# A change to a kernel

A Trainium2 kernel in Tile for eight cores. Each change is traced through the code before it is run; then its result is given, and at the end why.

## The inputs

From the reference program:

~~~python
kernel_name = 'mk_seq_preln_d1_jaxref_r4_206d28'
~~~

The reference program's inputs, by name, type and shape, before any split over the cores:

~~~text
L0_attn_x: bfloat16 [8, 1024, 256]
L0_attn_Wqkv: bfloat16 [256, 768]
L0_attn_Wo: bfloat16 [256, 256]
L0_attn_bo: bfloat16 [256]
L0_ffn_cn_w1: bfloat16 [256, 256]
L0_ffn_cn_b1: bfloat16 [256]
L0_ffn_cn_w2: bfloat16 [256, 128]
L0_ffn_cn_b2: bfloat16 [128]
L0_ffn_cn_w3: bfloat16 [128, 64]
L0_ffn_cn_b3: bfloat16 [64]
L0_ffn_cn_w4: bfloat16 [64, 1]
L0_ffn_cn_b4: bfloat16 [1]
L0_ffn_gc_w1: bfloat16 [256, 128]
L0_ffn_gc_b1: bfloat16 [128]
L0_ffn_gc_w2: bfloat16 [128, 64]
L0_ffn_gc_b2: bfloat16 [64]
L0_ffn_gc_w3: bfloat16 [64, 1]
L0_ffn_gc_b3: bfloat16 [1]
L0_ffn_adaptive_range: bfloat16 [1]
~~~

## The kernel

This version passes the check below.

~~~python
from contextlib import ExitStack
import ml_dtypes
import numpy as np
from concourse import bass, mybir
from concourse.libnrt import get_dma_mask_from_physical, logical_to_physical_core_id, PhysicalAddress
BF = mybir.dt.bfloat16
F32 = mybir.dt.float32
ACT = mybir.ActivationFunctionType
ALU = mybir.AluOpType
T, C, H, D = 1024, 256, 16, 16
G = 4
EPS = 1e-5
def input_shard_spec():
    return {"L0_attn_x": (("core_a", "core_b", "hbm"), None, None)}
def _constants():
    half = D // 2
    inv = 1.0 / 10000.0 ** (np.arange(half, dtype=np.float64) / half)
    ang = np.arange(T, dtype=np.float64)[None, :] * inv[:, None]
    cos = np.repeat(np.cos(ang), 2, axis=0)
    sin = np.repeat(np.sin(ang), 2, axis=0)
    sin[0::2] *= -1.0
    trig = np.tile(np.concatenate([cos, sin], axis=0), (4, 1))
    bf = ml_dtypes.bfloat16
    return trig.astype(bf), np.eye(128).astype(bf)
def kernel(tc, ins, outs):
    nc = tc.nc
    out = outs[0]
    trig_np, eye_np = _constants()
    trig_d = nc.inline_tensor(trig_np, name="c_trig")
    eye_d = nc.inline_tensor(eye_np, name="c_eye")
    I = {k.replace("L0_", ""): v for k, v in ins.items()}
    with (
        tc.sbuf_pool(name="const", bufs=1) as cp,
        tc.sbuf_pool(name="work", bufs=3) as wp,
        tc.psum_pool(name="ps", bufs=1) as pp,
        ExitStack() as stack,
    ):
        sp = stack.enter_context(tc.psum_pool(name="scores", bufs=3))
        nc.scalar.preload_act_table_set("natural_log_exp_and_others")
        xv = I["attn_x"][0].rearrange("(t p) c -> p t c", p=128)
        x = cp.tile([128, 8, C], BF, name="x")
        nc.sync.dma_start(out=x[:, 0:4, :], in_=xv[:, 0:4, :])
        wqkv = cp.tile([128, 2, 768], BF, name="wqkv")
        nc.scalar.dma_start(out=wqkv[:], in_=I["attn_Wqkv"][:, :].rearrange("(k p) n -> p k n", p=128))
        eye = cp.tile([128, 128], BF, name="eye")
        nc.sync.dma_start(out=eye[:], in_=eye_d[:, :])
        trig = cp.tile([128, T], BF, name="trig")
        nc.scalar.dma_start(out=trig[:], in_=trig_d[:, :])
        nc.sync.dma_start(out=x[:, 4:8, :], in_=xv[:, 4:8, :])
        def load(key, shape, view):
            t = cp.tile(shape, BF, name="w_" + key)
            nc.sync.dma_start(out=t[:], in_=view)
            return t
        wo = load("wo", [128, 2, C], I["attn_Wo"][:, :].rearrange("(k p) n -> p k n", p=128))
        w1 = load("w1", [128, 2, C], I["ffn_cn_w1"][:, :].rearrange("(k p) n -> p k n", p=128))
        w2 = load("w2", [128, 2, 128], I["ffn_cn_w2"][:, :].rearrange("(k p) n -> p k n", p=128))
        w3 = load("w3", [128, 64], I["ffn_cn_w3"][:, :])
        w4 = cp.tile([128, 2], BF, name="w4")
        nc.gpsimd.memset(w4[:], 0.0)
        b3 = cp.tile([128, 1], BF, name="b3")
        for j in range(2):
            nc.sync.dma_start(out=w4[64 * j : 64 * j + 64, j : j + 1], in_=I["ffn_cn_w4"][:, :])
            nc.sync.dma_start(
                out=b3[64 * j : 64 * j + 64, :], in_=I["ffn_cn_b3"][:].rearrange("(p o) -> p o", o=1)
            )
        b1 = load("b1", [128, 2], I["ffn_cn_b1"][:].rearrange("(k p) -> p k", p=128))
        b2 = load("b2", [128, 1], I["ffn_cn_b2"][:].rearrange("(p o) -> p o", o=1))
        b4 = load("b4", [128, 1], I["ffn_cn_b4"][:].partition_broadcast(128))
        g1 = load("g1", [128, 2, 128], I["ffn_gc_w1"][:, :].rearrange("(k p) n -> p k n", p=128))
        g2 = load("g2", [128, 64], I["ffn_gc_w2"][:, :])
        g3 = load("g3", [64, 1], I["ffn_gc_w3"][:, :])
        gb1 = load("gb1", [128, 1], I["ffn_gc_b1"][:].rearrange("(p o) -> p o", o=1))
        gb2 = load("gb2", [64, 1], I["ffn_gc_b2"][:].rearrange("(p o) -> p o", o=1))
        gb3 = load("gb3", [128, 1], I["ffn_gc_b3"][:].partition_broadcast(128))
        ar = load("ar", [128, 1], I["ffn_adaptive_range"][:].partition_broadcast(128))
        bo = load("bo", [128, C], I["attn_bo"][:].partition_broadcast(128))
        wq = cp.tile([128, 2, H, 32], BF, name="wq")
        wk = cp.tile([128, 2, H, 32], BF, name="wk")
        V = cp.tile([128, 8, H, 32], BF, name="V")
        xn = cp.tile([128, 8, C], BF, name="xn")
        xnT = cp.tile([128, 2, T], BF, name="xnT")
        Qa = cp.tile([128, G, T], BF, name="Qa")
        Ka = cp.tile([128, G, T], BF, name="Ka")
        Kr = cp.tile([128, G, T], BF, name="Kr")
        On = cp.tile([128, 8, C], BF, name="On")
        recs = cp.tile([128, 8, H], F32, name="recs")
        OT = cp.tile([128, 2, T], BF, name="OT")
        xb = cp.tile([128, 8, C], F32, name="xb")
        x1 = cp.tile([128, 8, C], F32, name="x1")
        x0 = cp.tile([128, 8, C], BF, name="x0")
        x0T = cp.tile([128, 2, T], BF, name="x0T")
        j0 = cp.tile([128, 8, C], BF, name="j0")
        n0 = cp.tile([128, 8, C], BF, name="n0")
        AB = cp.tile([128, 8, 2 * C], BF, name="AB")
        warm = cp.tile([128, 512], BF, name="warm")
        one = cp.tile([128, 1], BF, name="one")
        nc.gpsimd.memset(one[:], 1.0)
        ones = cp.tile([128, 1], BF, name="ones")
        nc.gpsimd.memset(ones[:], 1.0 / T)
        eps = cp.tile([128, 1], F32, name="eps")
        nc.gpsimd.memset(eps[:], EPS)
        tri = cp.tile([128, 2, 128], BF, name="tri")
        nc.gpsimd.memset(tri[:], 1.0)
        nc.gpsimd.affine_select(
            tri[:], tri[:], pattern=[[0, 2], [1, 128]], compare_op=ALU.is_ge, fill=0.0, base=0, channel_multiplier=-1
        )
        vcopy = nc.vector.tensor_copy
        def ln_stats(src, t0, n):
            mv = wp.tile([128, n, 2], F32, name="bnmv", bufs=3)
            for i in range(n):
                st = wp.tile([128, 6], F32, name="bnst", bufs=3)
                nc.vector.bn_stats(st[:], src[:, t0 + i, :])
                nc.vector.bn_aggr(mv[:, i, :], st[:])
            return mv
        def ln_apply(src, dst, t0, n, mv):
            r = wp.tile([128, n], F32, name="rstd", bufs=3)
            nc.scalar.activation(r[:], mv[:, :, 1], ACT.Ln, bias=eps[:])
            nc.scalar.activation(r[:], r[:], ACT.Exp, scale=-0.5)
            for i in range(n):
                nc.vector.tensor_scalar(
                    dst[:, t0 + i, :], src[:, t0 + i, :], mv[:, i, 0:1], r[:, i : i + 1], ALU.subtract, ALU.mult
                )
        misc_from = [(pp, "misc", 1)]
        I32 = mybir.dt.int32
        def ln_newton(src, dst, t0, n, mv, between={}):
            u = wp.tile([128, n], F32, name="nv", bufs=3)
            nc.vector.tensor_scalar(u[:], mv[:, :, 1], EPS, 0.5, ALU.add, ALU.mult)
            y = wp.tile([128, n], F32, name="ny", bufs=3)
            nc.vector.tensor_scalar(y[:].bitcast(I32), u[:].bitcast(I32), 1, None, ALU.logical_shift_right)
            nc.vector.tensor_scalar(y[:].bitcast(I32), y[:].bitcast(I32), -1, 0x5F3759DF - (1 << 22), ALU.mult, ALU.add)
            t = wp.tile([128, n], F32, name="nt", bufs=3)
            for it in range(2):
                nc.vector.tensor_tensor(t[:], y[:], y[:], ALU.mult)
                if it + 1 in between:
                    between[it + 1]()
                nc.vector.tensor_tensor(t[:], t[:], u[:], ALU.mult)
                nc.vector.scalar_tensor_tensor(y[:], t[:], 1.5, y[:], ALU.subtract, ALU.mult)
            for i in range(n):
                nc.vector.tensor_scalar(
                    dst[:, t0 + i, :], src[:, t0 + i, :], mv[:, i, 0:1], y[:, i : i + 1], ALU.subtract, ALU.mult
                )
        def misc(shape, dt, name):
            pool, tag, bufs = misc_from[0]
            return pool.tile(shape, dt, name=name, tag=tag, bufs=bufs)
        def transposes(src, dstT, t0, n, eng):
            ps = misc([128, 2, n, 128], BF, "tp")
            for i in range(n):
                for k in range(2):
                    nc.tensor.transpose(ps[:, k, i, :], src[:, t0 + i, k * 128 : (k + 1) * 128], eye[:])
            eng(dstT[:, :, t0 * 128 : (t0 + n) * 128], ps[:].rearrange("p k a b -> p k (a b)"))
        def project(w, dst, g, qt, ps):
            sl = slice(qt * 512, (qt + 1) * 512)
            for k in range(2):
                nc.tensor.matmul(
                    ps, w[:, k, 4 * g : 4 * g + 4, :].rearrange("p h d -> p (h d)"), xnT[:, k, sl],
                    start=(k == 0), stop=(k == 1),
                )
            nc.vector.tensor_tensor(dst[:, g, sl], ps, trig[:, sl], ALU.mult)
        swap = [i ^ 16 for i in range(32)]
        def rotate_k(g, c0, w):
            ks = wp.tile([128, 512], BF, name="ks", bufs=2)
            nc.vector.stream_shuffle(ks[:, 0:w], Ka[:, g, c0 : c0 + w], mask=swap)
            nc.vector.tensor_tensor(Kr[:, g, c0 : c0 + w], Ka[:, g, c0 : c0 + w], ks[:, 0:w], ALU.add)
        def project_k(g, qt, ps):
            project(wk, Ka, g, qt, ps)
            rotate_k(g, qt * 512, 512)
        def values(t, n, ps, eng):
            for j in range(n):
                for k in range(2):
                    nc.tensor.matmul(
                        ps[:, j, :], xnT[:, k, (t + j) * 128 : (t + j + 1) * 128], wqkv[:, k, 512:768],
                        start=(k == 0), stop=(k == 1),
                    )
            eng(V[:, t : t + n, :, 0:16], ps.rearrange("p j (h d) -> p j h d", d=16))
        def f_q(g, qt):
            return lambda: project(wq, Qa, g, qt, misc([128, 512], F32, "qp")[:])
        def f_k(g, qt):
            return lambda: project_k(g, qt, misc([128, 512], F32, "kp")[:])
        def f_v(t):
            return lambda: values(t, 2, misc([128, 2, C], F32, "vp")[:], vcopy)
        def units(qt):
            d = 4 * qt
            u = [[(kb, 0, 512, 0)] for kb in range(d)]
            return u + [[(d, 0, 512, 0)], [(d + 1, 128, 384, 0), (d + 3, 384, 128, 384)], [(d + 2, 256, 256, 0)]]
        order = [(0, 0), (1, 0), (0, 1), (1, 1), (2, 0), (3, 0), (2, 1), (3, 1)]
        steps = [(g, qt, u, i) for g, qt in order for i, u in enumerate(units(qt))]
        Ps, Os, osbs = {}, {}, {}
        def scores(s, pair):
            g, qt, unit, _ = steps[s]
            S = sp.tile([128, 2, 512], F32, name="S", tag="S", bufs=3)
            P = wp.tile([128, 2, 512], BF, name="P", bufs=8)
            Ps[s, pair] = P
            for kb, c0, w, off in unit:
                for j in range(2):
                    r = 32 * (2 * pair + j)
                    nc.tensor.matmul(
                        S[:, j, off : off + w],
                        Kr[r : r + 32, g, kb * 128 : (kb + 1) * 128],
                        Qa[r : r + 32, g, qt * 512 + c0 : qt * 512 + 512],
                        start=True, stop=True, skip_group_check=True,
                    )
            width = sum(u[2] for u in unit)
            nc.scalar.activation(P[:, :, 0:width], S[:, :, 0:width], ACT.Exp, scale=D**-0.5)
            for kb, c0, w, off in unit:
                if kb >= 4 * qt and s >= len(steps) - 2:
                    blk = P[:, :, off : off + 128]
                    nc.vector.tensor_tensor(blk, blk, tri[:], ALU.mult)
                elif kb >= 4 * qt:
                    blk = P[:, :, off : off + 128]
                    nc.gpsimd.affine_select(
                        blk, blk, pattern=[[0, 2], [1, 128]], compare_op=ALU.is_ge, fill=0.0,
                        base=0, channel_multiplier=-1,
                    )
        def weighted(s):
            g, qt, unit, i = steps[s]
            if i == 0:
                Os[g, qt] = pp.tile([128, 512], F32, name="O", tag="O", bufs=1)
            O = Os[g, qt]
            n = len(units(qt))
            for kb, c0, w, off in unit:
                for pair in range(2):
                    P = Ps[s, pair]
                    for j in range(2):
                        h = 2 * pair + j
                        nc.tensor.matmul(
                            O[32 * h : 32 * h + 32, c0:512], V[:, kb, 4 * g + h, :], P[:, j, off : off + w],
                            start=(i == 0), stop=(i == n - 1), skip_group_check=True,
                            tile_position=(0, 32 * h),
                        )
            return i == n - 1
        def normalize(g, t, osb, n):
            ps = misc([128, n, 4, 32], BF, "ot")
            for i in range(n):
                nc.tensor.transpose(
                    ps[:, i, :, :].rearrange("p h d -> p (h d)"), osb[:, i * 128 : (i + 1) * 128], eye[:]
                )
            rec = recs[:, t : t + n, 4 * g : 4 * g + 4].unsqueeze(3)
            nc.vector.reciprocal(rec, ps[:, :, :, 16:17])
            nc.vector.tensor_tensor(
                On[:, t : t + n, 64 * g : 64 * g + 64].rearrange("p t (h d) -> p t h d", d=16),
                ps[:, :, :, 0:16], rec.to_broadcast([128, n, 4, 16]), ALU.mult,
            )
        def flip(k, t, n, eng):
            ps = misc([128, n, 128], BF, "flip")
            for i in range(n):
                nc.tensor.transpose(ps[:, i, :], On[:, t + i, k * 128 : (k + 1) * 128], eye[:])
            eng(OT[:, k, t * 128 : (t + n) * 128], ps[:].rearrange("p a b -> p (a b)"))
        def finish_group(g, qt):
            osbs[g, qt] = wp.tile([128, 512], BF, name="osb", bufs=2)
            vcopy(osbs[g, qt][:], Os[g, qt][:])
        def out_proj(t, ks, dst):
            ps = misc([128, 2, C], F32, "yp")
            for j in range(2):
                for k in ks:
                    nc.tensor.matmul(
                        ps[:, j, :], OT[:, k, (t + j) * 128 : (t + j + 1) * 128], wo[:, k, :],
                        start=(k == ks[0]), stop=(k == ks[-1]),
                    )
            nc.vector.tensor_tensor(dst[:, t : t + 2, :], ps[:], xb[:, t : t + 2, :], ALU.add)
        def twist(t):
            q = [x0[:, t : t + 2, 64 * m : 64 * m + 64] for m in range(4)]
            z = [j0[:, t : t + 2, 64 * m : 64 * m + 64] for m in range(4)]
            nc.gpsimd.tensor_copy(z[0], q[2])
            nc.gpsimd.tensor_scalar(z[1], q[3], -1.0, None, ALU.mult)
            nc.gpsimd.tensor_scalar(z[2], q[0], -1.0, None, ALU.mult)
            nc.gpsimd.tensor_copy(z[3], q[1])
            nc.vector.tensor_scalar(n0[:, t : t + 2, :], x0[:, t : t + 2, :], -1.0, None, ALU.mult)
        def f_ab(t, eng):
            def go():
                ps = misc([128, 2 * C], F32, "abp")
                for k in range(2):
                    nc.tensor.matmul(
                        ps[:], x0T[:, k, t * 128 : (t + 1) * 128], wAB[:, k, :], start=(k == 0), stop=(k == 1)
                    )
                eng(AB[:, t, :], ps[:])
            return go
        gparts = [cp.tile([128, 2], F32, name=f"gs{i}") for i in range(2)]
        th0 = cp.tile([128, 4], F32, name="th0")
        def gsum(t0):
            ps = misc([128, 2], F32, "gm")
            for t in range(t0, t0 + 4):
                for k in range(2):
                    nc.tensor.matmul(
                        ps[:, k : k + 1], x0[:, t, k * 128 : (k + 1) * 128], ones[:],
                        start=(t == t0 and k == 0), stop=(t == t0 + 3), skip_group_check=True,
                    )
            nc.vector.tensor_copy(gparts[t0 // 4][:], ps[:])
        mvs = {}
        def first_half():
            def stats(t):
                out_proj(t, [0, 1], x1)
                mvs[t] = ln_stats(x1, t, 2)
            def apply(t):
                ln_apply(x1, x0, t, 2, mvs[t])
                twist(t)
            return stats, apply
        for dst, off, copy in ((wk, 256, nc.gpsimd.tensor_copy), (wq, 0, nc.gpsimd.tensor_copy)):
            src = wqkv[:, :, off : off + 256]
            for k in range(2):
                copy(dst[:, k, :, 0:16], src[:, k, :].rearrange("p (h d) -> p h d", d=16))
                s5 = src[:, k, :].rearrange("p (h i two) -> p h i two", i=8, two=2)
                d5 = dst[:, k, :, 16:32].rearrange("p h (i two) -> p h i two", two=2)
                copy(d5[:, :, :, 0], s5[:, :, :, 1])
                copy(d5[:, :, :, 1], s5[:, :, :, 0])
        nc.gpsimd.memset(V[:, :, :, 16:32], 1.0)
        def s_half():
            return sp.tile([128, 2, 512], F32, name="kq0", tag="S", bufs=3)[:, 0, :]
        def rstd(mv, n):
            r = wp.tile([128, n], F32, name="rstd", bufs=3)
            nc.scalar.activation(r[:], mv[:, :, 1], ACT.Ln, bias=eps[:])
            nc.scalar.activation(r[:], r[:], ACT.Exp, scale=-0.5)
            return r
        def shift(mv, r, n):
            nb = wp.tile([128, n], F32, name="nmean", bufs=3)
            nc.vector.scalar_tensor_tensor(nb[:], mv[:, :, 0], -1.0, r[:], ALU.mult, ALU.mult)
            return nb
        def apply_act(t, nb, r, i):
            nc.scalar.activation(
                xn[:, t, :], x[:, t, :], ACT.Identity, bias=nb[:, i : i + 1], scale=r[:, i : i + 1]
            )
        def apply_dve(t, mv, r, i):
            nc.vector.tensor_scalar(
                xn[:, t, :], x[:, t, :], mv[:, i, 0:1], r[:, i : i + 1], ALU.subtract, ALU.mult
            )
        def stats_into(mv, i, t):
            st = wp.tile([128, 6], F32, name="bnst", bufs=3)
            nc.vector.bn_stats(st[:], x[:, t, :])
            nc.vector.bn_aggr(mv[:, i, :], st[:])
        def flip_xn(t, n, dsts):
            for i in range(n):
                for k in range(2):
                    nc.tensor.transpose(dsts[k][:, i * 128 : (i + 1) * 128], xn[:, t + i, k * 128 : (k + 1) * 128], eye[:])
        def s_bf(name):
            return sp.tile([128, 2, 512], BF, name=name, tag="S", bufs=3)
        def start():
            nc.vector.memset(warm[:], 0.0)
            wps = misc([128, 512], F32, "warmp")
            for _ in range(11):
                nc.tensor.matmul(wps[:], warm[:, 0:128], warm[:], start=True, stop=True)
            mv = [wp.tile([128, 2, 2], F32, name=f"mv{i}", bufs=1) for i in range(4)]
            stats_into(mv[0], 0, 0)
            stats_into(mv[0], 1, 1)
            r0 = rstd(mv[0], 2)
            stats_into(mv[1], 0, 2)
            nb0 = shift(mv[0], r0, 2)
            stats_into(mv[1], 1, 3)
            apply_act(0, nb0, r0, 0)
            r1 = rstd(mv[1], 2)
            apply_act(1, nb0, r0, 1)
            for i in range(2):
                apply_dve(2 + i, mv[1], r1, i)
            ta, tb = misc([128, 512], BF, "tp0"), s_bf("tp1")[:, 0, :]
            flip_xn(0, 4, (ta, tb))
            stats_into(mv[2], 0, 4)
            nc.scalar.copy(xnT[:, 0, 0:512], ta[:])
            vcopy(xnT[:, 1, 0:512], tb)
            stats_into(mv[2], 1, 5)
            r2 = rstd(mv[2], 2)
            kp, qp = s_half(), s_half()
            for w, p in ((wk, kp), (wq, qp)):
                for k in range(2):
                    nc.tensor.matmul(
                        p, w[:, k, 0:4, :].rearrange("p h d -> p (h d)"), xnT[:, k, 0:512], start=(k == 0), stop=(k == 1)
                    )
            nc.vector.tensor_tensor(Ka[:, 0, 0:128], kp[:, 0:128], trig[:, 0:128], ALU.mult)
            rotate_k(0, 0, 128)
            nb2 = shift(mv[2], r2, 2)
            nc.vector.tensor_tensor(Qa[:, 0, 0:512], qp, trig[:, 0:512], ALU.mult)
            for i in range(2):
                apply_act(4 + i, nb2, r2, i)
            nc.vector.tensor_tensor(Ka[:, 0, 128:512], kp[:, 128:512], trig[:, 128:512], ALU.mult)
            scores(0, 0)
            scores(0, 1)
            rotate_k(0, 128, 384)
            project(wq, Qa, 1, 0, pp.tile([128, 512], F32, name="q10", tag="O", bufs=1)[:])
            project_k(1, 0, misc([128, 512], F32, "k10")[:])
            scores(1, 0)
            scores(1, 1)
            for i in range(2):
                stats_into(mv[3], i, 6 + i)
            scores(2, 0)
            values(0, 2, pp.tile([128, 2, C], F32, name="v0", tag="O", bufs=1)[:], vcopy)
            scores(2, 1)
            r3 = rstd(mv[3], 2)
            values(2, 2, misc([128, 2, C], F32, "v2")[:], vcopy)
            scores(3, 0)
            scores(3, 1)
            for i in range(2):
                apply_dve(6 + i, mv[3], r3, i)
        sgn = cp.tile([128, 1], F32, name="sgn")
        nc.gpsimd.memset(sgn[0:64, :], 1.0)
        nc.gpsimd.memset(sgn[64:128, :], -1.0)
        wAB = cp.tile([128, 2, 2 * C], BF, name="wAB")
        for k in range(2):
            nc.gpsimd.tensor_copy(wAB[:, k, 0:C], w1[:, k, :])
        nc.gpsimd.tensor_scalar(wAB[:, 0, C:], w1[:, 1, :], sgn[:], -1.0, ALU.mult, ALU.mult)
        nc.gpsimd.tensor_scalar(wAB[:, 1, C:], w1[:, 0, :], sgn[:], None, ALU.mult)
        g3r = cp.tile([64, 128], BF, name="g3r")
        nc.gpsimd.tensor_copy(g3r[:], g3[:].to_broadcast([64, 128]))
        b4h = cp.tile([128, 1], F32, name="b4h")
        nc.gpsimd.tensor_scalar(b4h[:], b4[:], 0.5, None, ALU.mult)
        gb3h = cp.tile([128, 1], F32, name="gb3h")
        nc.gpsimd.tensor_scalar(gb3h[:], gb3[:], 0.5, None, ALU.mult)
        c3 = cp.tile([128, 1], F32, name="c3")
        nc.gpsimd.tensor_scalar(c3[:], ar[:], 0.3, None, ALU.mult)
        c7 = cp.tile([128, 1], F32, name="c7")
        nc.gpsimd.tensor_scalar(c7[:], ar[:], 0.7, None, ALU.mult)
        mine = cp.tile([128, 8, C], BF, name="mine")
        cA = cp.tile([128, 1], F32, name="cA")
        def global_net():
            gm = wp.tile([128, 2], BF, name="gmean")
            nc.vector.tensor_tensor(gm[:], gparts[0][:], gparts[1][:], ALU.add)
            yield "PE", 0.05, 0.0
            ps = misc([128, 1], F32, "gh1")
            for k in range(2):
                nc.tensor.matmul(ps[:], g1[:, k, :], gm[:, k : k + 1], start=(k == 0), stop=(k == 1))
            yield "ACT", 0.15, 0.0
            gh1 = wp.tile([128, 1], BF, name="gh1s")
            nc.scalar.activation(gh1[:], ps[:], ACT.Gelu, bias=gb1[:])
            yield "PE", 0.03, 0.0
            ps = misc([64, 1], F32, "gh2")
            nc.tensor.matmul(ps[:], g2[:], gh1[:], start=True, stop=True)
            yield "ACT", 0.15, 0.0
            gh2 = wp.tile([64, 1], BF, name="gh2s")
            nc.scalar.activation(gh2[:], ps[:], ACT.Gelu, bias=gb2[:])
            yield "PE", 0.03, 0.0
            ps = misc([128, 1], F32, "gh3")
            nc.tensor.matmul(ps[:], g3r[:], gh2[:], start=True, stop=True)
            yield "ACT", 0.15, 0.0
            thg = wp.tile([128, 1], F32, name="thg")
            nc.scalar.activation(thg[:], ps[:], ACT.Tanh, bias=gb3h[:], scale=0.5)
            yield "DVE", 0.15, 0.0
            nc.vector.tensor_scalar(cA[:], thg[:], c7[:], 0.1, ALU.mult, ALU.add)
        chunks = [(0, 2), (2, 2), (4, 2), (6, 2), (0, 4)]
        def net(c, cyc):
            t0, n = chunks[c]
            w, half = 128 * n, 64 * n
            h1 = wp.tile([128, 2, 512], BF, name="h1", bufs=4)
            p1 = 0.19 * n
            yield "PE", 2 * p1, 0.16 * n if cyc else 0.0
            h1p = []
            for m in range(2):
                ps = fp.tile([128, 512], F32, name="h1p", tag="f", bufs=6)
                h1p.append(ps)
                if cyc == 0:
                    for k in range(2):
                        nc.tensor.matmul(
                            ps[:, 0:w], w1[:, k, m * 128 : (m + 1) * 128], x0T[:, k, t0 * 128 : t0 * 128 + w],
                            start=(k == 0), stop=(k == 1),
                        )
                else:
                    for i in range(n):
                        for q, d in enumerate(state[c, "diag"][i]):
                            nc.tensor.matmul(
                                ps[:, i * 128 : (i + 1) * 128],
                                AB[:, t0 + i, q * C + m * 128 : q * C + (m + 1) * 128], d,
                                start=(q == 0), stop=(q == 1), skip_group_check=True,
                            )
            yield "ACT", 0.3 + 0.22 * n, p1
            for m in range(2):
                nc.scalar.activation(h1[:, m, 0:w], h1p[m][:, 0:w], ACT.Gelu, bias=b1[:, m : m + 1])
            yield "PE", 0.19 * n, 0.09 * n
            ps = fp.tile([128, 512], F32, name="h2p", tag="f", bufs=6)
            for k in range(2):
                nc.tensor.matmul(ps[:, 0:w], w2[:, k, :], h1[:, k, 0:w], start=(k == 0), stop=(k == 1))
            yield "ACT", 0.15 + 0.11 * n, 0.0
            h2 = wp.tile([128, 512], BF, name="h2", bufs=4)
            nc.scalar.activation(h2[:, 0:w], ps[:, 0:w], ACT.Gelu, bias=b2[:])
            yield "PE", 0.1 * n, 0.0
            ps = fp.tile([128, 260], F32, name="h3p", tag="f", bufs=6)
            for j in range(2):
                nc.tensor.matmul(
                    ps[64 * j : 64 * j + 64, 0:half], w3[:], h2[:, j * half : (j + 1) * half], start=True, stop=True,
                    skip_group_check=True, tile_position=(0, 64 * j),
                )
            yield "ACT", 0.15 + 0.055 * n, 0.0
            h3 = wp.tile([128, 256], BF, name="h3", bufs=4)
            nc.scalar.activation(h3[:, 0:half], ps[:, 0:half], ACT.Gelu, bias=b3[:])
            yield "PE", 0.05, 0.0
            for i in range(n // 2):
                nc.tensor.matmul(
                    ps[:, 256 + i : 256 + n : n // 2], h3[:, i * 128 : (i + 1) * 128], w4[:], start=True, stop=True,
                    skip_group_check=True,
                )
            yield "ACT", 0.15, 0.0
            th = th0 if c == 4 else wp.tile([128, n], F32, name=f"th{n}", bufs=4)
            nc.scalar.activation(th[:], ps[:, 256 : 256 + n], ACT.Tanh, bias=b4h[:], scale=0.5)
            state[c, "th"] = th[:]
        def update(c, cyc):
            t0, n = chunks[c]
            def small(name):
                return wp.tile([128, n], F32, name=f"{name}{n}", bufs=4)
            cn = small("cn")
            nc.vector.tensor_scalar(cn[:], state[c, "th"], c3[:], cA[:], ALU.mult, ALU.add)
            if cyc == 2:
                for i in range(n):
                    base, js = state[c, "pre"][i]
                    nc.vector.scalar_tensor_tensor(
                        mine[:, t0 + i, :], js, cn[:, i : i + 1], base, ALU.mult, ALU.add
                    )
                return
            if cyc == 0:
                state[c, "c1"] = cn
                vs = (None, cn)
            else:
                c1 = state[c, "c1"]
                a, b, t = small("a"), small("b"), small("t")
                nc.vector.tensor_tensor(t[:], cn[:], c1[:], ALU.mult)
                nc.vector.tensor_tensor(b[:], cn[:], c1[:], ALU.add)
                nc.vector.tensor_scalar(a[:], t[:], -1.0, 1.0, ALU.mult, ALU.add)
                vs = state[c, "ab"] = (a, b)
            ds = []
            for i in range(n):
                dd = []
                for v in vs:
                    if v is None:
                        dd.append(eye[:])
                        continue
                    d = wp.tile([128, 128], BF, name="diag", bufs=16)
                    nc.vector.tensor_scalar(d[:], eye[:], v[:, i : i + 1], None, ALU.mult)
                    dd.append(d[:])
                ds.append(dd)
            state[c, "diag"] = ds
        def prefinal(c):
            t0, n = chunks[c]
            state[c, "pre"] = []
            for i in range(0, n, 2):
                yield "PE", 0.75, 0.0
                js = pp.tile([128, 2, C], F32, name="js", tag=("O", "misc")[c % 2], bufs=1)
                s2 = fp.tile([128, 2, C], F32, name="s2", tag="f", bufs=6)
                for dst, u, v in ((s2, x0, j0), (js, j0, n0)):
                    if dst is js:
                        yield "PE", 0.75, 0.2
                    for j in range(2):
                        da, db = state[c, "diag"][i + j]
                        nc.tensor.matmul(
                            dst[:, j, :], da, u[:, t0 + i + j, :], start=True, stop=False, skip_group_check=True
                        )
                        nc.tensor.matmul(
                            dst[:, j, :], db, v[:, t0 + i + j, :], start=False, stop=True, skip_group_check=True
                        )
                yield "DVE", 0.6, 0.9
                base = wp.tile([128, 2, C], F32, name="base", bufs=4)
                nc.vector.tensor_tensor(base[:], s2[:], x1[:, t0 + i : t0 + i + 2, :], ALU.add)
                state[c, "pre"] += [(base[:, j, :], js[:, j, :]) for j in range(2)]
        bad = cp.tile([1, 1], mybir.dt.int32, name="bad")
        DEN_MIN, DEN_MAX = 1e-20, 1e25
        low = cp.tile([128, 8 * H], F32, name="low")
        good = cp.tile([128, 8 * H], BF, name="good")
        def check_ranges():
            r = recs[:].rearrange("p t h -> p (t h)")
            return (
                lambda: nc.vector.tensor_scalar(low[:], r, 1.0 / DEN_MIN, None, ALU.is_le),
                lambda: nc.vector.scalar_tensor_tensor(good[:], r, 1.0 / DEN_MAX, low[:], ALU.is_ge, ALU.mult),
            )
        def count_bad():
            ps = misc([1, 8 * H], F32, "goods")
            nc.tensor.matmul(ps[:], one[:], good[:], start=True, stop=True)
            total = wp.tile([1, 1], F32, name="total", bufs=1)
            nc.vector.reduce_sum(total[:], ps[:], axis=mybir.AxisListType.X)
            nc.vector.tensor_scalar(bad[:], total[:], -1.0, float(128 * 8 * H), ALU.mult, ALU.add)
        def exact_softmax():
            span = 896 + T
            spare = AB[:].rearrange("p t c -> p (t c)")
            after = spare[:, 2048 : 2048 + span]
            before = j0[:].rearrange("p t c -> p (t c)")[:, 0:span]
            for m, base, step, cm in ((after, 896, -1, 1), (before, -896, 1, -1)):
                nc.gpsimd.memset(m, 0.0)
                nc.gpsimd.affine_select(
                    m, m, pattern=[[step, span]], compare_op=ALU.is_ge, fill=-1e30, base=base, channel_multiplier=cm
                )
            zero = wp.tile([128, 128], BF, name="zero", bufs=1)
            nc.gpsimd.memset(zero[:], 0.0)
            pick = spare[:, 0:2048].rearrange("p (h m) -> p h m", h=H)
            vcopy(pick, eye[:, 0:H].unsqueeze(2).to_broadcast([128, H, 128]))
            maxT = n0[:].rearrange("p t c -> p (t c)")[:, 0:T]
            rows = wp.tile([128, 4], F32, name="rows", bufs=1)
            nc.gpsimd.memset(rows[:], 0.0)
            for j in range(4):
                nc.gpsimd.memset(rows[32 * j : 32 * j + 32, j : j + 1], 1.0)
            ds = bass.ds
            with tc.For_i(0, 8, hint_engines=()) as t:
                top = wp.tile([128, 2, H], F32, name="top", bufs=2)
                with tc.For_i(0, G, hint_engines=()) as g:
                    for j in range(4):
                        qz = wp.tile([128, 128], BF, name="qz", bufs=4)
                        nc.vector.tensor_scalar(
                            qz[:], Qa[:, ds(g, 1), ds(t * 128, 128)].squeeze(1), rows[:, j : j + 1], None, ALU.mult
                        )
                        for half in range(2):
                            hs = slice(half * 512, half * 512 + 512)
                            ps = misc([128, 512], F32, "rowmax")
                            nc.tensor.matmul(ps[:], qz[:], Kr[:, ds(g, 1), hs].squeeze(1), start=True, stop=True)
                            nc.vector.tensor_tensor(
                                ps[:], ps[:], after[:, ds(896 + half * 512 - t * 128, 512)], ALU.add
                            )
                            nc.vector.reduce_max(
                                top[:, half : half + 1, ds(4 * g + j, 1)].squeeze(1), ps[:], axis=mybir.AxisListType.X
                            )
                neg = wp.tile([128, 128], BF, name="neg", bufs=2)
                nc.vector.memset(neg[:], 0.0)
                nc.vector.tensor_tensor(top[:, 0, :], top[:, 0, :], top[:, 1, :], ALU.max)
                nc.vector.tensor_scalar(neg[:, 0:H], top[:, 0, :], -1.0, None, ALU.mult)
                ps = misc([128, 128], BF, "maxp")
                nc.tensor.transpose(ps[:], neg[:], eye[:])
                vcopy(maxT[:, ds(t * 128, 128)], ps[:])
            O = [pp.tile([128, 512], F32, name="Ox", tag=tag, bufs=1) for tag in ("O", "misc")]
            with tc.For_i(0, G, hint_engines=()) as g:
                for qt in range(2):
                    nc.tensor.matmul(
                        O[qt][:], zero[:], trig[:, 0:512], start=True, stop=False, skip_group_check=True
                    )
                with tc.For_i(0, 8, hint_engines=()) as kb:
                    vb = wp.tile([128, 4, 32], BF, name="vb", bufs=2)
                    vcopy(vb[:], V[:, ds(kb, 1), ds(4 * g, 4), :].squeeze(1))
                    kz = wp.tile([128, 4, 128], BF, name="kz", bufs=2)
                    for j in range(4):
                        nc.vector.tensor_scalar(
                            kz[:, j, :], Kr[:, ds(g, 1), ds(kb * 128, 128)].squeeze(1), rows[:, j : j + 1], None, ALU.mult
                        )
                    for qt in range(2):
                        qs = slice(qt * 512, qt * 512 + 512)
                        for h in range(4):
                            r = 32 * h
                            ps = misc([128, 512], F32, "Sx")
                            nc.tensor.matmul(
                                ps[:], kz[:, h, :], Qa[:, ds(g, 1), qs].squeeze(1),
                                start=True, stop=False, skip_group_check=True,
                            )
                            nc.tensor.matmul(
                                ps[:], pick[:, ds(4 * g + h, 1), :].squeeze(1), maxT[:, qs], start=False, stop=True,
                                skip_group_check=True,
                            )
                            nc.vector.tensor_tensor(
                                ps[:], ps[:], before[:, ds(896 + qt * 512 - kb * 128, 512)], ALU.add
                            )
                            P = wp.tile([128, 512], BF, name="Px", bufs=4)
                            nc.scalar.activation(P[:], ps[:], ACT.Exp, scale=D**-0.5)
                            nc.tensor.matmul(
                                O[qt][r : r + 32, :], vb[:, h, :], P[:],
                                start=False, stop=False, skip_group_check=True, tile_position=(0, r),
                            )
                for qt in range(2):
                    osb = wp.tile([128, 512], BF, name="osb", bufs=2)
                    vcopy(osb[:], O[qt][:])
                    ps = misc([128, 4, 4, 32], BF, "ot")
                    for i in range(4):
                        nc.tensor.transpose(
                            ps[:, i, :, :].rearrange("p h d -> p (h d)"), osb[:, i * 128 : (i + 1) * 128], eye[:]
                        )
                    rec = wp.tile([128, 4, 4, 1], F32, name="recx", bufs=2)
                    nc.vector.reciprocal(rec[:], ps[:, :, :, 16:17])
                    nc.vector.tensor_tensor(
                        On[:, 4 * qt : 4 * qt + 4, ds(64 * g, 64)].rearrange("p t (h d) -> p t h d", d=16),
                        ps[:, :, :, 0:16], rec[:].to_broadcast([128, 4, 4, 16]), ALU.mult,
                    )
            for t in range(8):
                nc.vector.tensor_tensor(xb[:, t, :], x[:, t, :], bo[:], ALU.add)
            sums = wp.tile([128, 8, 2], F32, name="sums", bufs=1)
            with tc.For_i(0, 8, hint_engines=()) as t:
                on = wp.tile([128, C], BF, name="onx", bufs=1)
                vcopy(on[:], On[:, ds(t, 1), :].squeeze(1))
                ot = wp.tile([128, 2, 128], BF, name="otx", bufs=1)
                ps = misc([128, 2, 128], BF, "flip")
                for k in range(2):
                    nc.tensor.transpose(ps[:, k, :], on[:, k * 128 : (k + 1) * 128], eye[:])
                vcopy(ot[:], ps[:])
                ps = misc([128, C], F32, "yp")
                for k in range(2):
                    nc.tensor.matmul(ps[:], ot[:, k, :], wo[:, k, :], start=(k == 0), stop=(k == 1))
                xx = wp.tile([128, 1, C], F32, name="xx", bufs=1)
                nc.vector.tensor_tensor(xx[:], ps[:].unsqueeze(1), xb[:, ds(t, 1), :], ALU.add)
                vcopy(x1[:, ds(t, 1), :], xx[:])
                xt = wp.tile([128, 1, C], BF, name="xt", bufs=1)
                ln_newton(xx, xt, 0, 1, ln_stats(xx, 0, 1))
                vcopy(x0[:, ds(t, 1), :], xt[:])
                ps = misc([128, 2, 128], BF, "tp")
                gm = misc([128, 2], F32, "gm")
                for k in range(2):
                    xk = xt[:, 0, k * 128 : (k + 1) * 128]
                    nc.tensor.transpose(ps[:, k, :], xk, eye[:])
                    nc.tensor.matmul(gm[:, k : k + 1], xk, ones[:], start=True, stop=True, skip_group_check=True)
                vcopy(x0T[:, :, ds(t * 128, 128)], ps[:])
                vcopy(sums[:, ds(t, 1), :].squeeze(1), gm[:])
            for j in range(2):
                nc.vector.reduce_sum(
                    gparts[j][:], sums[:, 4 * j : 4 * j + 4, :].rearrange("p t k -> p k t"), axis=mybir.AxisListType.X
                )
            for t in (0, 2, 4, 6):
                twist(t)
            with tc.For_i(0, 4, hint_engines=()) as t:
                ps = misc([128, 2 * C], F32, "abp")
                for k in range(2):
                    nc.tensor.matmul(
                        ps[:], x0T[:, k, ds(t * 128, 128)], wAB[:, k, :], start=(k == 0), stop=(k == 1)
                    )
                vcopy(AB[:, ds(t, 1), :].squeeze(1), ps[:])
            for _ in net(4, 0):
                pass
        post_stats, post_apply = first_half()
        def f_norm(g, qt):
            return lambda: normalize(g, 4 * qt, osbs[g, qt], 4)
        def f_flip(k, qt):
            return lambda: flip(k, 4 * qt, 4, vcopy)
        def f_part(t):
            return lambda: out_proj(t, [0], xb)
        def f_stats(t):
            return lambda: post_stats(t)
        def f_apply(t):
            return lambda: post_apply(t)
        plan = {
            2: [lambda: transposes(xn, xnT, 4, 4, vcopy)], 3: [f_q(0, 1)], 4: [f_norm(0, 0)], 5: [f_k(0, 1)], 6: [f_v(4)],
            7: [f_norm(1, 0)], 8: [f_v(6)], 9: [f_q(1, 1)], 10: [f_q(2, 0)], 11: [f_k(1, 1)], 12: [f_q(3, 0)],
            14: [f_norm(0, 1)], 15: [f_k(2, 0)], 16: [f_k(3, 0)], 17: [f_k(2, 1)], 18: [f_flip(0, 0)], 19: [f_q(2, 1)],
            21: [f_norm(1, 1)], 22: [f_q(3, 1)],
            23: [f_flip(0, 1)], 24: [f_norm(2, 0)], 25: [f_part(4)], 26: [f_part(6)], 27: [f_norm(3, 0)],
            28: [f_k(3, 1)], 29: [f_flip(1, 0)], 30: [f_stats(0)], 31: [f_stats(2)], 32: [f_apply(0), f_apply(2)],
            34: [f_norm(2, 1)], 35: [lambda: transposes(x0, x0T, 0, 4, vcopy)], 36: [lambda: gsum(0)],
        }
        N = len(steps)
        ET = mybir.EngineType
        sent = [(0, 2), (2, 2), (4, 2), (6, 2)]
        every = [cp.tile([128, 8, n, C], BF, name=f"every{k}") for k, (_, n) in enumerate(sent)]
        comm = ExitStack()
        cc = comm.enter_context(
            tc.collective(replica_groups=[list(range(8))], shared_outs=[e[:] for e in every], sems=4)
        )
        with tc.manual_schedule(engines={ET.PE, ET.Activation, ET.DVE, ET.Pool}):
            start()
            for s in range(N + 1):
                if 3 < s + 1 < N:
                    scores(s + 1, 0)
                    scores(s + 1, 1)
                if s >= 1:
                    g, qt, unit, _ = steps[s - 1]
                    if weighted(s - 1) and (g, qt) != (G - 1, 1):
                        finish_group(g, qt)
                if 16 <= s < 24:
                    t = s - 16
                    nc.gpsimd.tensor_tensor(xb[:, t, :], x[:, t, :], bo[:], ALU.add)
                for f in plan.get(s, ()):
                    f()
            stack.close()
            fp = stack.enter_context(tc.psum_pool(name="ffn", bufs=6, reuse_waits="tile"))
            misc_from[0] = (fp, "f", 6)
            nc.scalar.preload_act_table_set("gelu_and_others")
            state = {}
            thread = net(4, 0)
            for _ in range(3):
                next(thread)
            g, qt = G - 1, 1
            osb = wp.tile([128, 512], BF, name="osb", bufs=2)
            for c0 in (0, 256):
                vcopy(osb[:, c0 : c0 + 256], Os[g, qt][:, c0 : c0 + 256])
            for t in (4, 6):
                normalize(g, t, osb[:, (t - 4) * 128 : (t - 2) * 128], 2)
            for t in (4, 6):
                flip(1, t, 2, vcopy)
            for t in (4, 6):
                ps = misc([128, 2, C], F32, "yp")
                for j in range(2):
                    nc.tensor.matmul(
                        ps[:, j, :], OT[:, 1, (t + j) * 128 : (t + j + 1) * 128], wo[:, 1, :], start=True, stop=True
                    )
                for j in range(2):
                    nc.vector.tensor_tensor(x1[:, t + j, :], ps[:, j, :], xb[:, t + j, :], ALU.add)
            for _ in range(4):
                next(thread)
            mv = ln_stats(x1, 4, 4)
            marks = check_ranges()
            ln_newton(x1, x0, 4, 4, mv, dict(zip((1, 2), marks)))
            for _ in thread:
                pass
            for t in range(4):
                f_ab(t, nc.scalar.copy)()
            count_bad()
            gsum(4)
            for t in (4, 6):
                transposes(x0, x0T, t, 2, nc.scalar.copy)
        for t in (4, 6):
            twist(t)
        with tc.If(nc.values_load(bad[0:1, 0:1], min_val=0, max_val=128 * 8 * H) != 0):
            exact_softmax()
        HOP = 0.2
        threads, free = {}, {"PE": 0.0, "ACT": 0.0, "DVE": 0.0}
        def spawn(name, gen, at, bias):
            part = next(gen, None)
            if part:
                threads[name] = [at, gen, part, bias]
        def drain(name):
            if name in threads:
                for _ in threads.pop(name)[1]:
                    pass
        def f_abs(c):
            t0, n = chunks[c]
            for t in range(t0, t0 + n):
                yield "PE", 0.5, 0.0
                ps = misc([128, 2 * C], F32, "abp")
                for k in range(2):
                    nc.tensor.matmul(
                        ps[:], x0T[:, k, t * 128 : (t + 1) * 128], wAB[:, k, :], start=(k == 0), stop=(k == 1)
                    )
                yield "DVE", 0.6, 0.0
                vcopy(AB[:, t, :], ps[:])
        now = [0.0]
        def life(c, first):
            n = chunks[c][1]
            for cyc in range(first, 3):
                if cyc == 1:
                    drain(("ab", c))
                for k, part in enumerate(net(c, cyc)):
                    if k == 1 and cyc == 0:
                        spawn(("ab", c), f_abs(c), now[0], 0.1)
                    if k == (2 if c < 2 else 4) and cyc == 2:
                        spawn(("pre", c), prefinal(c), now[0], 0.3)
                    yield part
                yield "DVE", 0.3 + (0.35 + 0.33 * n if cyc == 1 else 0.163 * n if cyc == 0 else 0.4 * n), 0.0
                if cyc == 2:
                    drain(("pre", c))
                update(c, cyc)
        def common():
            yield from global_net()
            spawn(1, first_half_life(1), now[0], 0.15)
            yield from first_half_life(0)
        def first_half_life(c):
            state[c, "th"] = th0[:, 2 * c : 2 * c + 2]
            yield "DVE", 0.65, 0.0
            update(c, 0)
            yield from life(c, 1)
        with tc.manual_schedule(engines={ET.PE, ET.Activation, ET.DVE}):
            spawn(0, common(), 0.0, 0.0)
            spawn(2, life(2, 0), 0.0, 0.3)
            spawn(3, life(3, 0), 0.0, 0.4)
            while threads:
                def start_of(name):
                    at, _, (engine, _, lead), bias = threads[name]
                    return max(at + HOP - lead, free[engine])
                name = min(threads, key=lambda k: start_of(k) + threads[k][3])
                at, gen, (engine, cost, lead), bias = threads[name]
                begin = start_of(name)
                end = max(begin + cost, at + HOP + 0.1)
                free[engine] = begin + cost
                now[0] = end
                part = next(gen, None)
                if part is None:
                    threads.pop(name, None)
                else:
                    threads[name][0], threads[name][2] = end, part
        def route(arm, rank):
            first = arm.logical - arm.logical % 8
            node = arm.node_id_4 & 1
            src = logical_to_physical_core_id(first + rank, node, trn_type="TRN2")
            dst = logical_to_physical_core_id(first, node, trn_type="TRN2")
            return PhysicalAddress.from_phys(dst), get_dma_mask_from_physical(src, dst)
        for arm in tc.SwitchCoreId([ET.Pool, ET.SP], n=512):
            rank = arm.logical % 8
            pa, mask = route(arm, rank)
            for k, (t0, n) in enumerate(sent):
                cc.remote_dma(
                    every[k][:, rank, :, :], mine[:, t0 : t0 + n, :], remote_sem=cc.sems[k], pid=pa.pnc,
                    routing_id=pa.rid, dma_engine_mask=mask,
                )
            if rank == 0:
                total = sum(bin(route(arm, r)[1]).count("1") for r in range(8))
                for k, (t0, n) in enumerate(sent):
                    nc.sync.dma_start(
                        out=out[0].rearrange("(t p) c -> p t c", p=128)[:, t0 : t0 + n, :], in_=mine[:, t0 : t0 + n, :]
                    )
                    cc.wait_inc(cc.sems[k], total, acquire=[every[k][:]])
                    for r in range(1, 8):
                        nc.sync.dma_start(
                            out=out[r].rearrange("(t p) c -> p t c", p=128)[:, t0 : t0 + n, :],
                            in_=every[k][:, r, :, :],
                        )
        comm.close()
~~~

## The check

Each version is built for the chip and then run in the instruction-level simulator with its race detector on. The run must end, and the outputs must be finite and agree with the reference within bounds. A version can fail by a data race, a semaphore race, a deadlock, NaN or inf, wrong values, a read of memory that it has not written, or a refusal by the build. The simulator fills memory that was never written with NaN and refuses most reads of bytes that still belong to an earlier tile. Tile gives a tile its slot at its first write; tiles of one tag take their slots in the order in which the code first writes them, while other ready work may be reordered; a deadlock over slots is found when the kernel is built.

## Change 1, to the kernel above

~~~diff
--- before.py
+++ after.py
@@ -431,7 +431,7 @@
             nc.scalar.activation(thg[:], ps[:], ACT.Tanh, bias=gb3h[:], scale=0.5)
             yield "DVE", 0.15, 0.0
             nc.vector.tensor_scalar(cA[:], thg[:], c7[:], 0.1, ALU.mult, ALU.add)
-        chunks = [(0, 2), (2, 2), (4, 2), (6, 2), (0, 4)]
+        chunks = [(0, 2), (2, 2), (4, 2), (6, 2), (0, 4), (4, 4)]
         def net(c, cyc):
             t0, n = chunks[c]
             w, half = 128 * n, 64 * n
@@ -809,8 +809,6 @@
                 if cyc == 1:
                     drain(("ab", c))
                 for k, part in enumerate(net(c, cyc)):
-                    if k == 1 and cyc == 0:
-                        spawn(("ab", c), f_abs(c), now[0], 0.1)
                     if k == (2 if c < 2 else 4) and cyc == 2:
                         spawn(("pre", c), prefinal(c), now[0], 0.3)
                     yield part
@@ -820,17 +818,24 @@
                 update(c, cyc)
         def common():
             yield from global_net()
-            spawn(1, first_half_life(1), now[0], 0.15)
-            yield from first_half_life(0)
-        def first_half_life(c):
-            state[c, "th"] = th0[:, 2 * c : 2 * c + 2]
+            spawn(1, half_life(1), now[0], 0.3)
+            yield from half_life(0)
+        def pair():
+            for k, part in enumerate(net(5, 0)):
+                if k == 1:
+                    for c in (2, 3):
+                        spawn(("ab", c), f_abs(c), now[0], 0.1)
+                yield part
+            spawn(3, half_life(3), now[0], 0.1)
+            yield from half_life(2)
+        def half_life(c):
+            state[c, "th"] = (th0 if c < 2 else state[5, "th"])[:, 2 * (c % 2) : 2 * (c % 2) + 2]
             yield "DVE", 0.65, 0.0
             update(c, 0)
             yield from life(c, 1)
         with tc.manual_schedule(engines={ET.PE, ET.Activation, ET.DVE}):
-            spawn(0, common(), 0.0, 0.0)
-            spawn(2, life(2, 0), 0.0, 0.3)
-            spawn(3, life(3, 0), 0.0, 0.4)
+            spawn(0, common(), 0.0, 0.1)
+            spawn(2, pair(), 0.0, 0)
             while threads:
                 def start_of(name):
                     at, _, (engine, _, lead), bias = threads[name]
~~~

### Trace

1. The diff, hunk by hunk.
   - Hunk 1: `chunks` gains index 5, `(4, 4)`, so `net(5, 0)` handles t = 4..7 with n = 4, w = 512, half = 256. It allocates a new work tag `th4`, [128, 4] F32.
   - Hunk 2: the spawn of `("ab", c)` leaves `life`.
   - Hunk 3: `first_half_life` becomes `half_life`, which serves all four chunks and slices `th0` or `state[5, "th"]`. `pair()` runs `net(5, 0)`, spawns both `f_abs`, then runs chunks 2 and 3 from cycle 1. The biases change: common 0.0 to 0.1, pair 0, thread 1 from 0.15 to 0.3, thread 3 to 0.1.
   - No semaphore, PSUM tag or DMA is altered.

2. Shapes of `net(5, 0)`. `x0T[:, k, t0 * 128 : t0 * 128 + w]` is columns 512..1023 of 1024, in bounds. The matmul N is 512, one fp32 bank. `h1[:, m, 0:w]` and `h2[:, 0:w]` fill their 512 columns, and `h3[:, 0:half]` its 256. The result columns `256 + i : 256 + n : n // 2` are {256, 258} for i = 0 and {257, 259} for i = 1, inside the 260-wide tile. Column 256 + 2j + i belongs to token block i of half j, so tanh column order is t = 4, 5, 6, 7.

3. Is the slice for chunk 3 right? `2 * (c % 2)` gives 0:2 for c = 2 and 2:4 for c = 3, hence t = 4, 5 and 6, 7. These match `chunks[2]` and `chunks[3]`. `update` then indexes `cn[:, i : i + 1]` with i in 0..1. The `th4` growth is a few bytes.

4. Is AB[4..7] written before `net(2, 1)` and `net(3, 1)`? `pair` spawns both `f_abs` at k == 1, and `life(c, 1)` calls `drain(("ab", c))` before `net(c, 1)`. Either they have ended or they are drained there. AB[0..3] comes from `f_ab(t, nc.scalar.copy)` earlier. So the removed spawn is replaced for chunks 2 and 3, and chunks 0 and 1 never ran cycle 0 in `life`.

5. Is every operand of the moved `update(c, 0)` written first? It reads
   `nc.vector.tensor_scalar(cn[:], state[c, "th"], c3[:], cA[:], ALU.mult, ALU.add)`.
   The only writer of `cA` is the last statement of `global_net`: `nc.vector.tensor_scalar(cA[:], thg[:], c7[:], 0.1, ALU.mult, ALU.add)`. For chunks 0 and 1 that precedes by `yield from global_net()`. For chunks 2 and 3 nothing in `pair` waits for it; only the host-side scheduler decides which is emitted first. Its loop therefore has to be run by hand. Key = max(at + 0.2 − lead, free) + bias.

6. First trips (T0 = common, T2 = pair).
   - Both at 0: T0 key 0.30, T2 0.20. T2 takes PE 0.2–1.72. `ab2`, `ab3` are spawned at 1.72.
   - T2 ACT (lead 0.76) starts 1.16, ends 2.34. T0's key is 1.82.
   - T0 PE 1.72–1.77. ab2 (2.02) PE 1.92–2.42.
   - T2 (2.42 against T0 2.44) PE 2.42–3.18.
   - T0 ACT 2.34–2.49. ab2 DVE 2.62–3.22.
   - T0 and ab3 tie at 3.28; T0 is earlier in the dict: PE 3.18–3.21.
   - ab3 PE 3.21–3.71. T2 ACT 3.38–3.97.

7. Middle trips.
   - ab2 PE 3.71–4.21 (key 3.81). ab3 DVE 3.91–4.51 (4.01). T0 ACT 3.97–4.12 (4.07).
   - T2 PE 4.21–4.61. ab2 DVE 4.51–5.11, then ends.
   - T0 PE 4.61–4.64 (4.71), the third global matmul.
   - T2 ACT 4.81–5.18 and ab3 PE 4.71–5.21 both have key 4.81; they use different engines, so either order leaves the same times.
   - T0 ACT 5.18–5.33 (5.28): `thg` is emitted. T0 now waits for DVE: max(5.53, 5.11) + 0.1 = 5.63.

8. Last trips.
   - T2 PE starts 5.38; its end is max(5.43, 5.48) = 5.48.
   - ab3 has key max(5.41, 5.11) + 0.1 = 5.51, below T0's 5.63, so ab3 takes DVE 5.41–6.01. T0's key moves to 6.01 + 0.1 = 6.11.
   - T2 ACT key is 5.68: 5.68–5.83. The tanh is emitted, `state[5, "th"]` is set, thread 3 is spawned at 5.83, and `half_life(2)` yields `"DVE", 0.65, 0.0`.
   - Now T2: max(5.83 + 0.2, 6.01) + 0 = 6.03. T0: 6.11. T3: 6.13. The loop picks T2.
   The `next(gen)` of T2 then runs `update(2, 0)`, emitting the read of `cA` while T0 still stands at the yield before its write.

9. Does anything rescue that order? The block is `tc.manual_schedule(engines={ET.PE, ET.Activation, ET.DVE})`; both instructions are on VectorE, and the reader is traced first. Dependency tracking follows access history, so a later write can only be ordered after the read. The Trainium skill states that the VectorE queue is strict FIFO. Is `cA` written anywhere earlier? `cA = cp.tile([128, 1], F32, name="cA")` has no memset, and `exact_softmax` does not touch it. So the first read of `cA` precedes its first write on every run.

10. Remaining places. Chunk 3: after T2 takes DVE to 6.68, T0 and T3 both stand at 6.78 and T0 comes first in the dict, so only chunk 2 is hit. PSUM tag `f` before that point: in trace order at most three tiles are unread together, under six. `spawn` inside `next` alters the dict outside any iteration, and names 1, 2, 3 do not collide. Later f-slot order past the fault was not traced further.

11. Weighing. The fault in step 8 is certain, since the cost model is evaluated at build time and is deterministic; the margin is 6.03 against 6.11. The scale and diagonal tiles of chunk 2 would be built from a `cA` that has not been written. The simulator's unwritten-read check should meet it before any NaN reaches an output; NaN, or a build refusal because the tile has no slot yet, are the next likeliest forms. The forecast is a read of never-written memory.

Verdict before the run: it reads memory that it has not written, or goes out of bounds (chance of passing: 5 in 100).

### Result

The version deadlocked.

~~~text
concourse.bass_interp.DeadlockException: Deadlock detected!
Tile cn2_1894 (needed by I-1895, InstTensorScalarPtr from kernel.py::494) is waiting for a slot of tag 'cn2' (without tag= or offset=, a tile's tag is its name) of pool 'work' (bufs=4); all of that tag's slots are held by cn2_1796, cn2_1814, cn2_1833, cn2_1845.
If the tiles on a line above must be live at the same time, raise bufs= for their tag or give some of them another tag.
Core 0, ins I-1899, InstTensorTensor from kernel.py::508 deadlocked waiting for instruction I-1895, InstTensorScalarPtr from kernel.py::494 to complete in instruction I-1899
Core 0, ins I-1900, InstTensorTensor from kernel.py::509 deadlocked waiting for instruction I-1895, InstTensorScalarPtr from kernel.py::494 to complete in instruction I-1900
Core 0, ins I-1900, InstTensorTensor from kernel.py::509 deadlocked waiting for instruction I-1899, InstTensorTensor from kernel.py::508 to start in instruction I-1900
Core 0, ins I-1901, InstTensorScalarPtr from kernel.py::510 deadlocked waiting for instruction I-1899, InstTensorTensor from kernel.py::508 to complete in instruction I-1901
Core 0, ins I-1901, InstTensorScalarPtr from kernel.py::510 deadlocked waiting for instruction I-1900, InstTensorTensor from kernel.py::509 to start in instruction I-1901
Core 0, ins I-1903, InstTensorScalarPtr from kernel.py::520 deadlocked waiting for instruction I-1901, InstTensorScalarPtr from kernel.py::510 to complete in instruction I-1903
Core 0, ins I-1905, InstTensorScalarPtr from kernel.py::520 deadlocked waiting for instruction I-1900, InstTensorTensor from kernel.py::509 to complete in instruction I-1905
Core 0, ins I-1905, InstTensorScalarPtr from kernel.py::520 deadlocked waiting for instruction I-1903, InstTensorScalarPtr from kernel.py::520 to start in instruction I-1905
[cut]
~~~

## Trying a fix

The message says that `cn2_1894` finds all four `cn2` slots held; it is cut after eight instruction lines. `update(c, 0)` keeps `cn` as `state[c, "c1"]` until `update(c, 1)` reads it for `t` and `b`. Running the emission loop onward gives VectorE cycle 0 for chunks 2, 3, 0, 1, then cycle 1 for chunk 2. Four `c1` tiles are live, and their readers stand behind the write that needs a fifth. The half-chunk start of `pair` causes this. That order needs five buffers for `cn` alone; the other small tiles end within their update. A second fault is hidden, found in steps 5 to 8: `update(2, 0)` reads `cA` before its write. `pair` must finish one shared global generator before it starts either chunk.

~~~diff
--- before.py
+++ after.py
@@ -491,5 +491,5 @@
             def small(name):
                 return wp.tile([128, n], F32, name=f"{name}{n}", bufs=4)
-            cn = small("cn")
+            cn = wp.tile([128, n], F32, name=f"cn{n}", bufs=5)
             nc.vector.tensor_scalar(cn[:], state[c, "th"], c3[:], cA[:], ALU.mult, ALU.add)
             if cyc == 2:
@@ -817,6 +817,7 @@
                     drain(("pre", c))
                 update(c, cyc)
+        shared_net = global_net()
         def common():
-            yield from global_net()
+            yield from shared_net
             spawn(1, half_life(1), now[0], 0.3)
             yield from half_life(0)
@@ -827,4 +828,6 @@
                         spawn(("ab", c), f_abs(c), now[0], 0.1)
                 yield part
+            for _ in shared_net:
+                pass
             spawn(3, half_life(3), now[0], 0.1)
             yield from half_life(2)
~~~

Five buffers hold four kept `c1` tiles and one cycle-1 `cn`, whose update then frees two. Draining `shared_net` emits only the `cA` write there, and `common` later resumes on an exhausted generator with unchanged times. The main risk is `js`: chunks 0 and 2 share `O`, 1 and 3 share `misc`. Run by hand, `update(2, 2)` precedes `js` of chunk 0, and `update(3, 2)` that of chunk 1. `diag` peaks within 16 and `f` within six. A pass is likely. Chance of passing: 88 in 100.

The patched version passed the check.

The pass confirms that five `cn` slots end the deadlock and that no second slot cycle follows. It does not test the `cA` hunk alone: that read before its write rests on the recount, since no run reported it. The patched version was not run on a chip. The patch cures both faults. It gives up no part of the change, only one spare buffer and the freedom to emit the rest of `global_net` after `pair` starts its chunks.

## Why change 1 failed

A tile's slot comes free only after its last use, for these `cn` tiles their last reader. If those readers stand behind the write that needs the slot on the same in-order queue, no order of the other engines can help.

The same line stood in the passing kernel with `bufs=4`. There chunks 2 and 3 had their own `life(c, 0)`. That kernel's pass implies that no further `cn` had to be written behind four held ones; its emission order was not recomputed by hand.

The second fault has its own rule: dependencies follow the traced order of accesses, so Tile does not make a read that is emitted before the first write wait for that write. The data needs of `update` do not steer the emission loop, so the code has to finish `global_net` before any chunk's `update(c, 0)`.

On a chip. The build stops while the instructions are being ordered, so no program exists and nothing reaches a chip.

The trace in hindsight. The places missed are steps 3 and 10. Step 3 checked `cn` only for its slice index. Step 10 counted live tiles only for tag `f` and left the work tags out. Continuing step 8's schedule settles it: after 6.03 the four `update(c, 0)` turns on DVE end near 9, while chunk 2's eight-part `net(2, 1)` ends near 11.

Recounted, steps 6 to 8 hold: 6.03 against 6.11. No run shows the `cA` fault, because the first build stopped over slots, and the patched version finishes `shared_net` before `half_life(2)` and thread 3 begin.

Step 11 ranked wrongly: a slot deadlock found in the build precedes any simulated read.

To carry over. When a change alters the order in which work streams are emitted, count for each tag the tiles carried across stages plus the one being allocated, and compare that with `bufs`. Where the count is larger, see whether the readers that would free a slot stand behind the new write. Do this before ranking faults that only a run can show.
